# A change to a kernel

A Trainium2 kernel in raw Bass. Each change is traced through the code before it is run; then its result is given, and at the end why.

## The inputs

From the reference program:

~~~python
kernel_name = 'mk_decoder_preln_d4_seqx_r8_e7a077'
~~~

The reference program's inputs, by name, type and shape:

~~~text
x: float32 [8, 256, 128]
ctx_1024: float32 [8, 256, 128]
mask_Bx1xSxS2_ff0: float32 [8, 1, 256, 256]
L0_attn_w_attn: float32 [384, 128]
L0_attn_b_attn: float32 [384]
L0_attn_la_attn: float32 [32, 128]
L0_attn_lb_attn: float32 [384, 32]
L0_attn_w_proj: float32 [128, 128]
L0_attn_b_proj: float32 [128]
L0_attn_la_proj: float32 [32, 128]
L0_attn_lb_proj: float32 [128, 32]
L0_xattn_Wq: float32 [128, 128]
L0_xattn_bq: float32 [128]
L0_xattn_Wk: float32 [128, 128]
L0_xattn_bk: float32 [128]
L0_xattn_Wv: float32 [128, 128]
L0_xattn_bv: float32 [128]
L0_xattn_Wo: float32 [128, 128]
L0_xattn_bo: float32 [128]
L0_ffn_w_gate: int32 [384, 128]
L0_ffn_w_up: int32 [384, 128]
L0_ffn_w_down: int32 [128, 384]
L1_attn_Wq: float32 [128, 128]
L1_attn_Wk: float32 [128, 128]
L1_attn_Wv: float32 [128, 128]
L1_attn_Wo: float32 [128, 128]
L1_xattn_Wgq: float32 [64, 128]
L1_xattn_bgq: float32 [64]
L1_xattn_Wgk: float32 [64, 128]
L1_xattn_bgk: float32 [64]
L1_xattn_w_gate: float32 []
L1_xattn_b_gate: float32 []
L1_xattn_Wh: float32 [128, 128]
L1_xattn_bh: float32 [128]
L1_ffn_gate_w: float32 [8, 128]
L1_ffn_w1: float32 [8, 128, 512]
L1_ffn_w2: float32 [8, 512, 128]
L2_attn_Wq: float32 [128, 128]
L2_attn_Wk: float32 [128, 128]
L2_attn_Wv: float32 [128, 128]
L2_attn_Wo: float32 [128, 128]
L2_xattn_Wq: float32 [128, 128]
L2_xattn_Wk: float32 [128, 128]
L2_xattn_Wv: float32 [128, 128]
L2_ffn_gate_w: float32 [16, 128]
L2_ffn_w1: float32 [16, 128, 256]
L2_ffn_w2: float32 [16, 256, 128]
L3_xattn_wo_w: float32 [128, 128]
L3_xattn_wo_b: float32 [128]
L3_ffn_router_w: float32 [8, 128]
L3_ffn_expert_gate: float32 [8, 128, 256]
L3_ffn_expert_up: float32 [8, 128, 256]
L3_ffn_expert_down: float32 [8, 256, 128]
L3_ffn_shared_gate: float32 [128, 256]
L3_ffn_shared_up: float32 [128, 256]
L3_ffn_shared_down: float32 [256, 128]
~~~

## The kernel

This version passes the check below. Parts that the changes do not touch are left out, as marked.

~~~python
from contextlib import ExitStack
from dataclasses import dataclass
import numpy as np
import concourse.bass as bass
from concourse import mybir
F32 = mybir.dt.float32
BF16 = mybir.dt.bfloat16
I32 = mybir.dt.int32
ALU = mybir.AluOpType
ACT = mybir.ActivationFunctionType
AX = mybir.AxisListType
P = 128
B, S, D = 8, 256, 128
TPB = S // P
NT = B * TPB
H, HD = 16, 8
VW = HD + 1
BIG = -1.0e30
# ... lines 19 to 22 left out
        self.sem, self.n = sem, n
# ... lines 24 to 34 left out
    def step(self, ins):
        ins.then_inc(self.count.sem, 1)
        self.k += 1
        self.eng.wait_ge(self.count.sem, self.count.now(self.b, self.k))
# ... lines 39 to 54 left out
        def sb(name, shape, dt=F32):
            return ctx.enter_context(nc.sbuf_tensor(name, shape, dt))
# ... lines 57 to 65 left out
        self.ident = sb("ident", [P, P])
# ... lines 67 to 72 left out
def layernorm_scales(nc, mem, name, sem):
    with nc.Block() as block:
        @block.scalar
        def _(act):
            act.preload_act_table_set("natural_log_exp_and_others")
            nc.scalar.activation(mem.lnv[:], mem.mv[:, :, 1], ACT.Ln, bias=mem.eps[:]).then_inc(sem, 1)
            act.wait_ge(sem, 1)
            nc.scalar.activation(mem.rstd[:], mem.lnv[:], ACT.Exp, scale=-0.5).then_inc(sem, 1)
# ... lines 81 to 109 left out
def load_and_turn(nc, mem, w, dram):
    with ExitStack() as ctx:
        sems = ctx.enter_context(Semaphores(nc))
        def sb(name, shape, dt=F32):
            return ctx.enter_context(nc.sbuf_tensor(name, shape, dt))
        def sem(name):
            return sems(name)
# ... lines 117 to 133 left out
        loaded, first, casts = sem("weights_loaded"), sem("x_loaded"), sem("dequantized")
# ... lines 135 to 182 left out
        with nc.Block() as block:
            @block.sync
            def _(sp):
                for dst, src in firsts:
                    sp.dma_start(dst, src).then_inc(first, 16)
# ... lines 188 to 192 left out
            def _(pool):
                steps = Chain(pool, Count(built, 0))
                nc.gpsimd.iota(lane[:], pattern=[[0, P]], base=0, channel_multiplier=1).then_inc(lanes, 1)
                for dst in (mem.ident, mem.identb):
                    steps.step(nc.gpsimd.memset(dst[:], 0.0))
                    steps.step(nc.gpsimd.affine_select(out=dst[:], in_=dst[:], compare_op=ALU.not_equal, fill=1.0,
                                                       base=0, pattern=[[-1, P]], channel_multiplier=1))
                steps.step(nc.gpsimd.memset(w["causal"][:], 0.0))
                steps.step(nc.gpsimd.affine_select(out=w["causal"][:], in_=w["causal"][:], compare_op=ALU.is_ge,
                                                   fill=BIG, base=0, pattern=[[-1, P]], channel_multiplier=1))
                steps.step(nc.gpsimd.memset(w["strict"][:], 0.0))
                steps.step(nc.gpsimd.affine_select(out=w["strict"][:], in_=w["strict"][:], compare_op=ALU.is_gt,
                                                   fill=BIG, base=0, pattern=[[1, P]], channel_multiplier=-1))
# ... lines 206 to 213 left out
                steps.step(nc.gpsimd.affine_select(out=tri[half:P, 1, 3 * half:S], in_=tri[half:P, 1, 3 * half:S],
                                                   compare_op=ALU.is_ge, fill=BIG, base=0, pattern=[[-1, half]],
                                                   channel_multiplier=1))
                for dst in (w["sel"][:],):
                    steps.step(nc.gpsimd.memset(dst, 0.0))
                    for off in (0, 32):
                        steps.step(nc.gpsimd.affine_select(out=dst, in_=dst, compare_op=ALU.not_equal, fill=1.0,
                                                           base=-off, pattern=[[-1, H], [0, P]], channel_multiplier=1))
                steps.step(nc.gpsimd.memset(w["rows"][:], 1.0))
                steps.step(nc.gpsimd.affine_select(out=w["rows"][:], in_=w["rows"][:], compare_op=ALU.is_ge, fill=0.0, base=0,
                                                   pattern=[[-HD, H]], channel_multiplier=1))
                steps.step(nc.gpsimd.affine_select(out=w["rows"][:], in_=w["rows"][:], compare_op=ALU.is_ge, fill=0.0,
                                                   base=HD - 1, pattern=[[HD, H]], channel_multiplier=-1))
                steps.step(nc.gpsimd.memset(w["neg_ones"][:], -1.0))
                steps.step(nc.gpsimd.memset(w["neg_tri"][:], -1.0))
                steps.step(nc.gpsimd.affine_select(out=w["neg_tri"][:], in_=w["neg_tri"][:], compare_op=ALU.is_ge,
                                                   fill=0.0, base=0, pattern=[[-1, P]], channel_multiplier=1))
                steps.step(nc.gpsimd.memset(w["ones"][:], 1.0))
                steps.step(nc.gpsimd.memset(w["earlier"][:], 1.0))
                steps.step(nc.gpsimd.affine_select(out=w["earlier"][:], in_=w["earlier"][:], compare_op=ALU.is_gt,
                                                   fill=0.0, base=0, pattern=[[1, P]], channel_multiplier=-1))
                steps.step(nc.gpsimd.memset(mem.ones_row[:], 1.0))
                steps.step(nc.gpsimd.memset(mem.eps[:], EPS))
                steps.step(nc.gpsimd.iota(w["desc_int"][:], pattern=[[-1, 16]], base=16, channel_multiplier=0))
                steps.step(nc.gpsimd.memset(w["nm"][:], 0.0))
                steps.step(nc.gpsimd.memset(w["causal_f"][:], 0.0))
# ... lines 240 to 245 stand in the diff
                pe.wait_ge(built, 4)
                pe.wait_ge(loaded, 16 * len(loads))
                for i, (src, dst) in enumerate(turns):
# ... lines 249 to 254 left out
                    nc.tensor.transpose(psum[i % rings][0:src.shape[1], 0:r], src, mem.ident[0:r, 0:r]).then_inc(turned, 1)
# ... lines 256 to 260 left out
            def _(act):
                for i, (src, dst) in enumerate(turns):
                    if i % 2 == 0:
                        act.wait_ge(turned, i + 1)
                        nc.scalar.copy(dst, psum[i % rings][0:src.shape[1], 0:src.shape[0]]).then_inc(moved_act, 1)
            @block.vector
            def _(dve):
# ... lines 268 to 279 left out
                dve.wait_ge(first, 16)
# ... lines 281 to 284 left out
                for j in range(3):
                    nc.vector.tensor_scalar(ffn_nat[:, j, :], ffn_int[:, j, :], float(np.float32(1.0 / 127.0)), None,
                                            ALU.mult).then_inc(casts, 1)
# ... lines 288 to 325 left out
def multi_head(nc, mem, w, name, *, wq=None, wq_rot=None, wk=None, wk_rot=None, wv=None, wo, bq=None, bk=None, bv=None,
               bo=None, cross=False, lower=True, mask=None, dram_mask=None, scale=1.0, stick=False, relu=False):
    KEYS = (P, S) if lower else (S, S)
    FIRST = (0, P) if lower else (0, 0)
    AT = (0, S)
    WIDTH = S + S - FIRST[1]
    RING, LAG = 4, 3
    QUADS = H // 4
    rope = wq_rot is not None
    with ExitStack() as ctx:
        sems = ctx.enter_context(Semaphores(nc))
        def sb(n, shape, dt=F32):
            return ctx.enter_context(nc.sbuf_tensor(f"{name}_{n}", shape, dt))
# ... lines 339 to 350 left out
        probs = sb("probs", [P, RING, 2 * S])
        rec, y, yT = sb("rec", [P, TPB, H, 1]), sb("y", [P, TPB, D]), sb("yT", [P, S])
# ... lines 353 to 358 left out
        psT, psQ, psK, psO = ps("psT"), ps("psQ"), ps("psK"), ps("psO")
        bank = [ps(f"bank{i}") for i in range(RING)]
        O = psO[:, 0:TPB * H * VW].rearrange("p (t h e) -> p t h e", t=TPB, h=H)
# ... lines 362 to 369 left out
        s_proj, s_q, s_k, s_v = count("projected"), count("q_ready"), count("k_ready", H), count("v_ready")
        s_score, s_max = count("scores_done", H), count("max_done", H)
        s_mturned, s_nm = count("max_turned"), count("neg_max_ready")
        s_logit, s_prob, s_pv = count("logits_done", H), count("probs_ready", H), count("pv_done", H)
        s_y, s_yturned, s_yT, s_out, s_x = (count("y_ready"), count("y_turned"), count("yT_ready"),
# ... lines 375 to 377 left out
        s_z, s_min, s_act, s_ln = count("z_copied", H), count("z_clamped", QUADS), count("exp_done", QUADS), count("ln_done", QUADS)
# ... lines 379 to 381 left out
        with nc.Block() as block:
# ... lines 383 to 571 left out
            def _(act):
# ... lines 573 to 575 left out
                def keep_h(b):
                    act.wait_ge(s_hturned.sem, s_hturned.now(b, 1))
                    nc.scalar.copy(hT[:], pair[0]).then_inc(s_hT.sem, 1)
                def batch(b, final):
                    if wq is not None and not rope:
# ... lines 581 to 584 left out
                        nc.scalar.mul(qT[:], psQ[:, 0:S], scale if stick else 1.0).then_inc(s_q.sem, 1)
                    if stick:
                        for c in range(QUADS):
                            d = soft[:, 4 * c:4 * c + 4, :]
                            act.wait_ge(s_min.sem, s_min.now(b, c + 1))
                            nc.scalar.activation(d, d, ACT.Exp).then_inc(s_act.sem, 1)
                            act.wait_ge(s_act.sem, s_act.now(b, c + 1))
                            nc.scalar.activation(d, d, ACT.Ln, bias=1.0).then_inc(s_ln.sem, 1)
                    if dram_mask is not None:
                        act.wait_ge(s_mt.sem, s_mt.now(b, 1))
                        act.wait_ge(s_sum.sem, s_sum.before(b, H))
                        nc.scalar.copy(mcol[:], psQ[:]).then_inc(s_mcol.sem, 1)
                    for g in range(H):
# ... lines 598 to 600 left out
                        act.wait_ge(s_pv.sem, s_pv.now(b, g - RING + 1))
                        nc.scalar.activation(probs[:, g % RING, 0:WIDTH], src[:, 0:WIDTH], ACT.Exp,
                                             scale=1.0 if stick else scale
# ... lines 604 to 611 left out
                    act.wait_ge(s_out.sem, s_out.before(b, 1))
                    nc.scalar.copy(yT[:], turned_y).then_inc(s_yT.sem, 1)
# ... lines 614 to 616 left out
            def _(dve):
# ... lines 618 to 622 left out
                def keys_and_values(b, steps):
# ... lines 624 to 638 left out
                    dve.wait_ge(s_pv.sem, s_pv.before(b, H))
# ... lines 640 to 645 left out
                    nc.vector.tensor_copy(v[:, :, :, 0:HD], source).then_inc(s_v.sem, 1)
# ... lines 647 to 649 left out
                    for g in range(H):
                        nc.vector.tensor_scalar(kTm[:, g, :], keys, w["rows"][:, g:g + 1], None, ALU.mult).then_inc(s_k.sem, 1)
                def batch(b, final):
                    steps.batch(b)
                    if stick:
                        for c in range(QUADS + 1):
# ... lines 656 to 662 left out
                            if c > 0:
                                dve.wait_ge(s_ln.sem, s_ln.now(b, c))
# ... lines 665 to 697 left out
                    dve.wait_ge(s_pv.sem, s_pv.now(b, H))
                    side = y[:].rearrange("p t (h e) -> p t h e", h=H)
                    if stick:
# ... lines 701 to 703 left out
                        nc.vector.tensor_tensor(side, side, O[:, :, :, 0:HD], ALU.add).then_inc(s_y.sem, 1)
                    else:
                        steps.step(nc.vector.reciprocal(rec[:], O[:, :, :, HD:VW]))
                        dve.wait_ge(s_yturned.sem, s_yturned.before(b, 1))
                        nc.vector.tensor_tensor(side, O[:, :, :, 0:HD], rec[:].to_broadcast([P, TPB, H, HD]),
                                                ALU.mult).then_inc(s_y.sem, 1)
                    if not final and not rope:
                        keys_and_values(b + 1, steps)
                    dve.wait_ge(s_out.sem, s_out.now(b, 1))
# ... lines 713 to 716 left out
                    nc.vector.tensor_tensor(tile2(mem.x, b), tile2(mem.x, b), add, ALU.add).then_inc(s_x.sem, 1)
                    if not final and rope:
                        keys_and_values(b + 1, steps)
                    dve.wait_ge(s_x.sem, s_x.now(b, 1))
# ... lines 721 to 724 left out
                first = Chain(dve, Count(first_chain, 0))
                normalize(nc, mem, dve, first, 0, h).then_inc(s_h.sem, 1)
                keys_and_values(0, first)
# ... lines 728 to 731 left out
    cross: object
    far: object
    scores: tuple
# ... lines 735 to 741 stand in the diff
        sems = ctx.enter_context(Semaphores(nc))
        def sb(n, shape, dt=F32):
            return ctx.enter_context(nc.sbuf_tensor(f"{name}_{n}", shape, dt))
        def ps(n):
            return ctx.enter_context(nc.psum_tensor(f"{name}_{n}", [P, 512], F32))
        def sem(n):
            return sems(f"{name}_{n}")
        h = sb("h", [P, TPB, D])
        hT = sb("hT", [P, 2, S])
# ... lines 751 to 767 stand in the diff
        s_q, s_qT, s_k, s_kT = sem("q_projected"), sem("qT_ready"), sem("k_projected"), sem("kT_ready")
        s_qm, s_km = sem("q_masked"), sem("k_masked")
        s_vp, s_v = sem("v_projected"), sem("v_ready")
# ... lines 771 to 785 stand in the diff
                    for j in range(4):
                        last = nc.gpsimd.tensor_scalar(dst[:, b % 3, j, :], src[:, b % 3, :], w["rows4"][:, j:j + 1], None, ALU.mult)
                    last.then_inc(done, 1)
                def keep_x(b):
                    pool.wait_ge(s_bias_kept, 1)
                    pool.wait_ge(s_h, b + 1)
                    at = mem.x[:, b * TPB:(b + 1) * TPB, :]
                    nc.gpsimd.tensor_tensor(at, at, out_bias[:].unsqueeze(1).to_broadcast([P, TPB, D]), ALU.add).then_inc(s_biased, 1)
                for b in range(B):
                    if rope:
                        pool.wait_ge(s_rq, b + 1)
                        if b >= 3:
                            pool.wait_ge(s_fill, FILLS * (b - 2))
                        nc.gpsimd.tensor_tensor(qT[:, b % 3, :], turned[:, 0, :], turned[:, 1, :], ALU.add).then_inc(s_qT, 1)
                        pool.wait_ge(s_rk, b + 1)
                        if b >= 3:
                            pool.wait_ge(s_lf, FILLS * (b - 2))
                        nc.gpsimd.tensor_tensor(kT[:, b % 3, :], turned[:, 2, :], turned[:, 3, :], ALU.add).then_inc(s_kT, 1)
                    variants(kT, km, b, [(s_kT, b + 1)] + ([(s_fill, FILLS * (b - 2))] if b >= 3 else []), s_km)
                    variants(qT, qm, b, [(s_qT, b + 1)] + ([(s_lf, FILLS * (b - 2))] if b >= 3 else []), s_qm)
                    if biased:
# ... lines 807 to 817 stand in the diff
                        pe.wait_ge(s_rk if rope else s_kT, b)
                    for t in range(TPB):
                        last = nc.tensor.transpose(psM[:, t * P:(t + 1) * P], h[:, t, :], mem.ident[:])
# ... lines 821 to 823 left out
                def queries(b):
                    pe.wait_ge(s_hT, b + 1)
                    nc.tensor.matmul(psM[:, 0:S], wq, hT[:, b % 2, :], start=True, stop=True)
                    if rope:
                        nc.tensor.matmul(psM[:, S:2 * S], wq_rot, hT[:, b % 2, :], start=True, stop=True).then_inc(s_q, 1)
                    else:
                        nc.tensor.matmul(psM[:, S:2 * S], wk, source(b), start=True, stop=True).then_inc(s_q, 1)
                def keys(b):
                    pe.wait_ge(s_rq, b + 1)
# ... lines 833 to 839 stand in the diff
                    if b >= 2:
                        pe.wait_ge(s_nm, b - 1)
                        if b >= 3:
                            pe.wait_ge(s_x, b - 2)
                    pe.wait_ge(s_hT, b + 1)
                    src = source(b)
                    for t in range(TPB):
                        last = nc.tensor.matmul(psN[:, t * P:(t + 1) * P], src[:, t * P:(t + 1) * P], wv, start=True, stop=True)
                    last.then_inc(s_vp, 1)
                def fill(b, r, k):
                    i = FILLS * b + 3 * r + k
# ... lines 851 to 854 left out
                    rows = slice(32 * g, 32 * g + 32)
                    nc.tensor.matmul(psS[i % 2][:], qT[rows, b % 3, t * P:(t + 1) * P], km[rows, b % 3, :, u * P:(u + 1) * P],
                                     start=True, stop=True).then_inc(s_fill, 1)
                def logits(b, r, k):
# ... lines 859 to 861 left out
                    rows = slice(32 * r, 32 * r + 32)
# ... lines 863 to 868 left out
                def shift(b, r, k):
                    rows = slice(32 * r, 32 * r + 32)
# ... lines 871 to 874 left out
                    else:
                        for a in range(4):
                            nc.tensor.matmul(psL[k][:, a * P:(a + 1) * P], w["sel4"][rows, a, :], nm[rows, P:S],
                                             start=False, stop=False, skip_group_check=True)
                def hide(k):
                    if k < 2:
                        at = psL[k][:].rearrange("p (a q) -> p a q", a=2)
                        two = mem.identb[:].unsqueeze(1).to_broadcast([P, 2, P])
                        last = nc.tensor.matmul(at[:, :, 0:P], mask.near, two, start=False, stop=True, skip_group_check=True)
                        if mask.cross is not None:
                            last = nc.tensor.matmul(at[:, :, P:S], mask.cross, two, start=False, stop=True, skip_group_check=True)
                    else:
                        last = nc.tensor.matmul(psL[k][:], mask.far, mem.identb[:].unsqueeze(1).to_broadcast([P, 4, P]),
                                                start=False, stop=True, skip_group_check=True)
                    last.then_inc(s_lf, 1)
                def weigh(b, r):
# ... lines 891 to 904 stand in the diff
                    pe.wait_ge(s_v, min(b + 2, B))
                    if b >= 2:
                        pe.wait_ge(s_x, b - 1)
# ... lines 908 to 926 stand in the diff
                    if rope:
                        keys(b)
                    values(b)
                pe.wait_ge(s_km, 1)
                for r in range(4):
                    for k in range(3):
                        fill(0, r, k)
                turn_max(0)
                for b in range(B):
                    ahead = b + 1 < B
                    for r in range(4):
# ... lines 938 to 948 left out
                        if ahead:
                            fill(b + 1, r, 1)
                        logits(b, r, 2)
                        shift(b, r, 1)
                        if ahead:
                            fill(b + 1, r, 2)
# ... lines 955 to 959 left out
                        elif b > 0:
                            weigh(b - 1, 3)
                        if r == 0 and b + 2 < B:
# ... lines 963 to 969 stand in the diff
                            if b > 0:
                                project(b - 1)
                            if b + 2 < B and rope:
                                keys(b + 2)
                        if r == 3:
                            if b + 2 < B:
                                values(b + 2)
# ... lines 977 to 990 stand in the diff
                        act.wait_ge(s_vp, b - 1)
                    nc.scalar.copy(hT[:, b % 2, :], psM[:, 0:S]).then_inc(s_hT, 1)
                def keep_qk(b):
                    act.wait_ge(s_q, b + 1)
                    if b >= 3:
                        act.wait_ge(s_fill, FILLS * (b - 2))
                        act.wait_ge(s_lf, FILLS * (b - 2))
                        act.wait_ge(s_qm, b - 2)
                        act.wait_ge(s_km, b - 2)
                    for dst, at, bias, done in ((qT, psM[:, 0:S], bq, s_qT), (kT, psM[:, S:2 * S], bk, s_kT)):
                        if bias is None:
# ... lines 1002 to 1012 stand in the diff
                        keep_qk(b)
                for b in range(B):
                    for r in range(4):
                        for k in range(3):
                            i = FILLS * b + 3 * r + k
                            act.wait_ge(s_lf, i + 1)
# ... lines 1019 to 1037 stand in the diff
                    xb = mem.x[:, b * TPB:(b + 1) * TPB, :]
                    mean = mem.mv[:, b * TPB:(b + 1) * TPB, 0:1].to_broadcast([P, TPB, D])
                    rstd = mem.rstd[:, b * TPB:(b + 1) * TPB].unsqueeze(2).to_broadcast([P, TPB, D])
                    steps.step(nc.vector.tensor_tensor(h[:], xb, mean, ALU.subtract))
                    nc.vector.tensor_tensor(h[:], h[:], rstd, ALU.mult).then_inc(s_h, 1)
                def rotate(b):
                    dve.wait_ge(s_q, b + 1)
                    if b >= 1:
                        dve.wait_ge(s_qT, b)
                    nc.vector.tensor_tensor(turned[:, 0:2, :], psM[:].rearrange("p (a s) -> p a s", a=2), w["rope"][:],
                                            ALU.mult).then_inc(s_rq, 1)
                def rotate_keys(b):
                    dve.wait_ge(s_k, b + 1)
                    if b >= 1:
                        dve.wait_ge(s_kT, b)
                    nc.vector.tensor_tensor(turned[:, 2:4, :], psM[:].rearrange("p (a s) -> p a s", a=2), w["rope"][:],
                                            ALU.mult).then_inc(s_rk, 1)
                def keep_v(b):
# ... lines 1056 to 1063 stand in the diff
                    dve.wait_ge(s_fill, i + 1)
                    if k == 0:
                        if b >= 1 and r == 0:
# ... lines 1067 to 1070 left out
                    at = psS[i % 2][:].rearrange("p (j n) -> p j n", j=4)
                    if mask.scores[k] is None:
                        nc.vector.tensor_reduce(dst, at, AX.X, ALU.max).then_inc(s_red, 1)
# ... lines 1074 to 1076 left out
                    steps.step(nc.vector.tensor_tensor(masked[:].rearrange("p (j n) -> p j n", j=4), at,
                                                       mask.scores[k].unsqueeze(1).to_broadcast([P, 4, P]), ALU.add))
                    nc.vector.tensor_reduce(dst, masked[:].rearrange("p (j n) -> p j n", j=4), AX.X, ALU.max).then_inc(s_red, 1)
                def gather_max(b):
                    dve.wait_ge(s_red, FILLS * (b + 1))
                    steps.step(nc.vector.tensor_tensor(mx[:, 1, :, 0:4], part[:, 0, :, :], part[:, 1, :, :], ALU.max))
                    nc.vector.tensor_copy(mx[:, :, :, 4:8], mx[:, :, :, 0:4]).then_inc(s_mx, 1)
                def negate(b):
                    dve.wait_ge(s_mxt, b + 1)
                    steps.step(nc.vector.tensor_scalar(hi[:], psN[:, 0:S], -1.0, None, ALU.mult))
                    steps.step(nc.vector.tensor_scalar(hil[:], hi[:], w["low4"][:, 0:1], None, ALU.mult))
                    if b >= 1:
# ... lines 1089 to 1100 stand in the diff
                    dve.wait_ge(s_out, b + 1)
                    xb = mem.x[:, b * TPB:(b + 1) * TPB, :]
                    nc.vector.tensor_tensor(xb, xb, psN[:, 0:S].rearrange("p (t d) -> p t d", t=TPB), ALU.add).then_inc(s_x, 1)
                    dve.wait_ge(s_x, b + 1)
# ... lines 1105 to 1111 left out
                for b in range(2):
                    next_h(b + 1)
                    if rope:
                        rotate(b)
# ... lines 1116 to 1122 left out
                for b in range(B):
                    ahead = b + 1 < B
                    for r in range(4):
# ... lines 1126 to 1135 stand in the diff
                            if b + 2 < B and rope:
                                rotate_keys(b + 2)
                        if r == 3:
# ... lines 1139 to 1146 left out
                divide(B - 1)
                settle_x(B - 1)
def single_head(nc, mem, w, name, kind):
    gnosis, causal, dilated = kind == "gnosis", kind == "causal", kind == "dilated"
    KEYS = (P, S) if causal else (S, S)
    SC = float(D) ** -0.5
    with ExitStack() as ctx:
        sems = ctx.enter_context(Semaphores(nc))
        def sb(n, shape, dt=F32):
            return ctx.enter_context(nc.sbuf_tensor(f"{name}_{n}", shape, dt))
# ... lines 1157 to 1164 left out
        if gnosis:
            gT, sig, mixed = sb("gT", [GN, 2, S]), sb("tanh", [P, TPB, S]), sb("mixed", [P, TPB, S])
            y, yT = sb("y", [P, TPB, D]), sb("yT", [P, S])
        mx, neg, total, rec = sb("mx", [P, TPB, 1]), sb("neg", [P, TPB]), sb("total", [P, TPB]), sb("rec", [P, TPB])
        e, eT = sb("e", [P, TPB, S]), sb("eT", [P, TPB, S])
        psT, psQ, psV, psS, psG, psE, psO, psY = (ps(n) for n in ("psT", "psQ", "psV", "psS", "psG", "psE", "psO", "psY"))
# ... lines 1171 to 1175 left out
        s_eturned, s_eT, s_pv = count("e_turned"), count("eT_ready"), count("pv_done")
        s_y, s_yturned, s_yT, s_out, s_x = (count(n) for n in ("y_ready", "y_turned", "yT_ready", "out_done", "x_done"))
        chain = count("dve_chain", 8 + 2 * gnosis + dilated)
        layernorm_scales(nc, mem, name, scales)
        with nc.Block() as block:
# ... lines 1181 to 1190 left out
            def _(pe):
# ... lines 1192 to 1217 left out
                def batch(b, final):
# ... lines 1219 to 1225 left out
                    for t in range(TPB):
                        at = psS[:, t * S:t * S + KEYS[t]]
                        last = nc.tensor.matmul(at, qT[:, t * P:(t + 1) * P], kT[:, 0:KEYS[t]], start=True, stop=gnosis,
                                                skip_group_check=True)
# ... lines 1230 to 1258 left out
                    if gnosis:
                        pe.wait_ge(s_y.sem, s_y.before(b, 1))
                    else:
                        pe.wait_ge(s_x.sem, s_x.before(b, 1))
# ... lines 1263 to 1267 left out
                    last.then_inc(s_pv.sem, 1)
                    if not final and dilated:
                        turn(b + 1)
                    if gnosis:
                        pe.wait_ge(s_y.sem, s_y.now(b, 1))
                        pe.wait_ge(s_x.sem, s_x.before(b, 1))
# ... lines 1274 to 1277 left out
                        pe.wait_ge(s_yT.sem, s_yT.now(b, 1))
# ... lines 1279 to 1284 left out
                        last.then_inc(s_out.sem, 1)
# ... lines 1286 to 1295 left out
                def keep_h(b):
                    act.wait_ge(s_hturned.sem, s_hturned.now(b, 1))
                    act.wait_ge(s_score.sem, s_score.before(b, 1))
                    nc.scalar.copy(hT[:], psT[:, 0:S]).then_inc(s_hT.sem, 1)
# ... lines 1300 to 1398 left out
def normalize_and_turn(nc, mem, w, name, hT, h_all=None, router=None):
    with ExitStack() as ctx:
        sems = ctx.enter_context(Semaphores(nc))
        def sb(n, shape, dt=F32):
            return ctx.enter_context(nc.sbuf_tensor(f"{name}_{n}", shape, dt))
# ... lines 1404 to 1406 left out
        psT = ctx.enter_context(nc.psum_tensor(f"{name}_psT", [P, 512], F32))
# ... lines 1408 to 1475 left out
def turn_scaled(nc, mem, w, name, h_all, score, hsT):
    with ExitStack() as ctx:
# ... lines 1478 to 1481 left out
        psT = ctx.enter_context(nc.psum_tensor(f"{name}_psX", [P, 512], F32))
# ... lines 1483 to 1508 left out
def experts(nc, mem, w, name, members, func, gates=None, stats=True):
# ... lines 1510 to 1517 left out
        def sb(n, shape, dt=F32):
            return ctx.enter_context(nc.sbuf_tensor(f"{name}_{n}", shape, dt))
# ... lines 1520 to 1618 left out
def route_expert_choice(nc, mem, w, name, logits, gates, E, keep):
    with ExitStack() as ctx:
        sems = ctx.enter_context(Semaphores(nc))
        def sb(n, shape, dt=F32):
            return ctx.enter_context(nc.sbuf_tensor(f"{name}_{n}", shape, dt))
        def sem(n):
            return sems(f"{name}_{n}")
        R = B * E
        mx, total = sb("mx", [P, NT, 1]), sb("total", [P, NT, 1])
        ex, ready = sb("exp", [P, NT, E]), sb("probs", [P, TPB, B, E])
        rows, left = sb("rows", [R, S]), [sb(f"left{i}", [R, S]) for i in range(2)]
# ... lines 1630 to 1634 left out
        with nc.Block() as block:
            @block.vector
            def _(dve):
# ... lines 1638 to 1649 left out
                at = rows
                for i in range(keep // 8):
                    steps.step(nc.vector.max(best[:], at[:]))
                    steps.step(nc.vector.match_replace(left[i % 2][:], best[:], at[:], -1.0))
                    at = left[i % 2]
# ... lines 1655 to 1660 left out
            def _(act):
                act.wait_ge(chain, 2)
                nc.scalar.activation(ex[:], ex[:], ACT.Exp).then_inc(e_done, 1)
# ... lines 1664 to 1681 left out
def route_top2(nc, mem, w, name, logits, gates, E, capacity):
    with ExitStack() as ctx:
        sems = ctx.enter_context(Semaphores(nc))
        def sb(n, shape, dt=F32):
            return ctx.enter_context(nc.sbuf_tensor(f"{name}_{n}", shape, dt))
        def sem(n):
            return sems(f"{name}_{n}")
        wide = [P, NT, E]
        probs, rest, equal, count = sb("probs", wide), sb("rest", wide), sb("equal", wide), sb("count", wide)
# ... lines 1691 to 1696 left out
        with nc.Block() as block:
            @block.scalar
            def _(act):
                nc.scalar.activation(probs[:], logits[:], ACT.Exp, scale=-1.0).then_inc(e_done, 1)
# ... lines 1701 to 1703 left out
                nc.tensor.matmul(psR[:, 0, :, :], w["earlier"][:], count[:], start=True, stop=True)
# ... lines 1705 to 1729 left out
def route_top1(nc, mem, w, name, logits, gates, score, E):
    with ExitStack() as ctx:
        sems = ctx.enter_context(Semaphores(nc))
        def sb(n, shape, dt=F32):
            return ctx.enter_context(nc.sbuf_tensor(f"{name}_{n}", shape, dt))
        def sem(n):
            return sems(f"{name}_{n}")
        top, key, equal = sb("top", [P, NT, 1]), sb("key", [P, NT, 1]), sb("equal", [P, NT, E])
        chain, e_done = sem("chain"), sem("exp_done")
        with nc.Block() as block:
# ... lines 1740 to 1747 left out
            def _(act):
                act.wait_ge(chain, 1)
                nc.scalar.activation(score[:], top[:, :, 0], ACT.Exp, scale=-1.0).then_inc(e_done, 1)
def decoder(nc, dram, out):
    with ExitStack() as ctx:
        def sb(name, shape, dt=F32):
            return ctx.enter_context(nc.sbuf_tensor(name, shape, dt))
        mem = Mem(nc, ctx)
# ... lines 1756 to 1763 left out
        w["rope"] = sb("rope_cos_sin", [P, 2, S])
# ... lines 1765 to 1774 left out
        w["strict"] = sb("strict", [P, P], BF16)
        w["offset"] = sb("offset", [P, P], I32)
        w["sel"], w["nm"] = sb("sel", [P, H, P], BF16), sb("neg_max", [P, S], BF16)
# ... lines 1778 to 1783 stand in the diff
        w["late"] = ctx.enter_context(nc.semaphore("experts_loaded"))
        load_and_turn(nc, mem, w, dram)
        at, af, tb, tf = w["causal"][:], w["causal_f"][:], w["trinity"], w["trinity_f"]
        causal = Hidden(at, None, at, (af, None, af))
        trinity = Hidden(tb[:, 0, 0:P], tb[:, 1, 0:P], tb[:, 1, P:S], (tf[:, 0, 0:P], tf[:, 1, 0:P], tf[:, 1, P:S]))
        qk = float(HD) ** -0.5
        W0 = w["L0_attn_w_attn"]
        quad_heads(nc, mem, w, "L0a", wq=W0[:, 0:P], wk=W0[:, P:2 * P], wv=W0[:, 2 * P:3 * P], wo=w["L0_attn_w_proj"][:],
                   bq=0, bk=1, bv=2, bo=3, mask=causal, scale=qk)
        quad_heads(nc, mem, w, "L0x", wq=w["L0_xattn_Wq"][:], wk=w["L0_xattn_Wk"][:], wv=w["L0_xattn_Wv"][:],
                   wo=w["L0_xattn_Wo"][:], bq=3, bk=4, bv=5, bo=7, cross=True, mask=trinity, scale=qk)
# ... lines 1795 to 1797 left out
        multi_head(nc, mem, w, "L1a", wq=w["L1_attn_Wq"][:], wk=w["L1_attn_Wk"][:], wv=w["L1_attn_Wv"][:],
                   wo=w["L1_attn_Wo"][:], scale=qk, stick=True)
# ... lines 1800 to 1865 left out
~~~

## The check

Each version is built for the chip and then run in the instruction-level simulator with its race detector on. The run must end, and the outputs must be finite and agree with the reference within bounds. A version can fail by a data race, a semaphore race, a deadlock, NaN or inf, wrong values, a read of memory that it has not written, or a refusal by the build. The simulator fills memory that was never written with NaN and refuses most reads of bytes that still belong to an earlier tile.

## Change 1, to the kernel above

~~~diff
--- before.py
+++ after.py
@@ -240,6 +240,16 @@
                 steps.step(nc.gpsimd.affine_select(out=w["causal_f"][:], in_=w["causal_f"][:], compare_op=ALU.is_ge,
                                                    fill=BIG, base=0, pattern=[[-1, P]], channel_multiplier=1))
                 steps.step(nc.gpsimd.tensor_copy(w["trinity_f"][:], tri[:]))
+                steps.step(nc.gpsimd.memset(w["place"][:], 0.0))
+                for a in range(2):
+                    for r in range(2):
+                        at = w["place"][:, a, :].rearrange("p (j r e) -> p j r e", j=4, r=2)[:, :, r, 0:HD]
+                        steps.step(nc.gpsimd.affine_select(out=at, in_=at, compare_op=ALU.not_equal, fill=1.0, base=-64 * a - 32 * r,
+                                                           pattern=[[-HD, 4], [-1, HD]], channel_multiplier=1))
+                steps.step(nc.gpsimd.memset(w["spread"][:], 0.0))
+                at = w["spread"][:].rearrange("p (i e) -> p i e", e=16)
+                steps.step(nc.gpsimd.affine_select(out=at, in_=at, compare_op=ALU.not_equal, fill=1.0, base=-HD,
+                                                   pattern=[[-16, 8], [0, 16]], channel_multiplier=1))
                 w["built"] = steps.k
             @block.tensor
             def _(pe):
@@ -735,7 +745,7 @@
 def quad_heads(nc, mem, w, name, *, wq, wk, wv, wo, wq_rot=None, wk_rot=None, bq=None, bk=None, bv=None, bo=None,
                cross=False, mask, scale):
     KINDS = ((0, 0), (1, 0), (1, 1))
-    FILLS = 12
+    FILLS, SLOT = 12, 36
     rope = wq_rot is not None
     biased = bo is not None
     with ExitStack() as ctx:
@@ -751,17 +761,18 @@
         qT, kT = sb("qT", [P, 3, S]), sb("kT", [P, 3, S])
         qm, km = sb("qm", [P, 3, 4, S]), sb("km", [P, 3, 4, S])
         turned = sb("roped", [P, 4, S]) if rope else None
-        v = sb("v", [P, 3, TPB, H, VW])
+        v = sb("v", [P, 3, TPB * H * SLOT])
         mx, part = sb("mx", [P, TPB, 4, 32]), sb("mx_part", [P, 2, 4, 4])
         masked = sb("masked", [P, 512])
         hi, hil, nm = sb("max_hi", [P, S], BF16), sb("max_hi_low", [P, S], BF16), sb("neg_max", [P, S], BF16)
         probs = sb("probs", [P, 2, 3, 512])
-        rec, y, yT = sb("rec", [P, TPB, H, 1]), sb("y", [P, TPB, D]), sb("yT", [P, S])
+        raw, rec, yT = sb("raw", [P, 2, S]), sb("rec", [P, 2, S]), sb("yT", [P, 2, S])
+        wo_rows = sb("wo_rows", [P, 2, P])
         out_bias = sb("out_bias", [P, D]) if biased else None
         psS = [ps("psS0"), ps("psS1")]
         psL = [ps("psLA"), ps("psLB"), ps("psLC")]
         psO, psM, psN = ps("psO"), ps("psM"), ps("psN")
-        O = psO[:, 0:TPB * H * VW].rearrange("p (t h e) -> p t h e", t=TPB, h=H)
+        O = psO[:].rearrange("p (a q) -> p a q", a=2)
         scales, consts = sem("scales"), sem("consts")
         s_bias, s_bias_kept, s_biased = sem("bias_row"), sem("bias_kept"), sem("x_biased")
         s_h, s_turn, s_hT = sem("h_ready"), sem("h_turned"), sem("hT_ready")
@@ -771,15 +782,20 @@
         s_fill, s_red = sem("scores_filled"), sem("scores_reduced")
         s_mx, s_mxt, s_nm = sem("max_ready"), sem("max_turned"), sem("neg_max_ready")
         s_lf, s_prob, s_pv = sem("logits_filled"), sem("probs_ready"), sem("pv_done")
-        s_y, s_yt, s_yT, s_out, s_x = sem("y_ready"), sem("y_turned"), sem("yT_ready"), sem("out_done"), sem("x_done")
+        s_raw, s_den, s_ln, s_rec = sem("raw_ready"), sem("sums_spread"), sem("log_ready"), sem("reciprocal_ready")
+        s_yT, s_out, s_x = sem("yT_ready"), sem("out_done"), sem("x_done")
         s_rq, s_rk = sem("q_roped"), sem("k_roped")
         chain = sem("dve_chain")
         layernorm_scales(nc, mem, name, scales)
         with nc.Block() as block:
             @block.gpsimd
             def _(pool):
-                nc.gpsimd.memset(v[:], 1.0).then_inc(consts, 1)
+                nc.gpsimd.memset(v[:], 0.0).then_inc(consts, 1)
                 nc.gpsimd.memset(mx[:], 0.0).then_inc(consts, 1)
+                pool.wait_ge(consts, 2)
+                for i in range(3):
+                    at = v[:, i, :].rearrange("p (g e) -> p g e", e=SLOT)
+                    nc.gpsimd.memset(at[:, :, HD:VW], 1.0).then_inc(consts, 1)
                 def variants(src, dst, b, used, done):
                     for sm, value in used:
                         pool.wait_ge(sm, value)
@@ -807,11 +823,14 @@
                         keep_x(b)
             @block.tensor
             def _(pe):
+                def out_rows():
+                    for a in range(2):
+                        last = nc.tensor.matmul(psN[:, (a + 1) * P:(a + 2) * P], w["place"][:, a, :], wo, start=True, stop=True)
+                    last.then_inc(s_bias, 1)
                 def out_bias_row():
-                    pe.wait_ge(consts, 2)
                     nc.tensor.matmul(psN[:, 0:D], mem.ones_row[0:1, 0:P], mem.bias[0:1, bo, :], start=True, stop=False)
                     nc.tensor.matmul(psN[:, 0:D], w["bias_cols"][:, bv:bv + 1].to_broadcast([P, P]), wo, start=False,
-                                     stop=True).then_inc(s_bias, 1)
+                                     stop=True)
                 def turn(b):
                     pe.wait_ge(s_h, b + 1)
                     if b >= 1:
@@ -833,7 +852,7 @@
                     nc.tensor.matmul(psM[:, 0:S], wk, hT[:, b % 2, :], start=True, stop=True)
                     nc.tensor.matmul(psM[:, S:2 * S], wk_rot, hT[:, b % 2, :], start=True, stop=True).then_inc(s_k, 1)
                 def values(b):
-                    if b == 0 and biased:
+                    if b == 0:
                         pe.wait_ge(s_bias_kept, 1)
                     if b == 1:
                         pe.wait_ge(s_v, 1)
@@ -891,14 +910,21 @@
                     pe.wait_ge(s_prob, FILLS * b + 3 * r + 3)
                     pe.wait_ge(s_v, b + 1)
                     if r == 0 and b >= 1:
-                        pe.wait_ge(s_y, b)
-                    for j in range(4):
-                        g = 4 * r + j
-                        first = probs[:, r % 2, j // 2, (j % 2) * S:(j % 2) * S + S]
-                        low = probs[:, r % 2, 2, j * P:(j + 1) * P]
-                        nc.tensor.matmul(O[:, 0, g, :], first[:, 0:P], v[:, b % 3, 0, g, :], start=True, stop=True)
-                        nc.tensor.matmul(O[:, 1, g, :], first[:, P:S], v[:, b % 3, 0, g, :], start=True, stop=False)
-                        last = nc.tensor.matmul(O[:, 1, g, :], low, v[:, b % 3, 1, g, :], start=False, stop=True)
+                        pe.wait_ge(s_raw, b)
+                    a, odd = divmod(r, 2)
+                    for t in range(TPB):
+                        for j in range(4):
+                            g = 4 * r + j
+                            at = (t * H + g) * SLOT - 16 * odd
+                            rows = slice(32 * j, 32 * j + 32)
+                            if t == 0:
+                                nc.tensor.matmul(O[rows, a, :], v[:, b % 3, at:at + 32],
+                                                 probs[:, r % 2, j // 2, (j % 2) * S:(j % 2) * S + S],
+                                                 start=odd == 0, stop=False, skip_group_check=True)
+                            else:
+                                last = nc.tensor.matmul(O[rows, a, P:S], v[:, b % 3, at:at + 32],
+                                                        probs[:, r % 2, 2, j * P:(j + 1) * P],
+                                                        start=False, stop=odd == 1, skip_group_check=True)
                     last.then_inc(s_pv, 1)
                 def turn_max(b):
                     pe.wait_ge(s_mx, b + 1)
@@ -908,19 +934,22 @@
                     for t in range(TPB):
                         last = nc.tensor.transpose(psN[:, t * P:(t + 1) * P], mx[:, t, :, :].rearrange("p r c -> p (r c)"), mem.ident[:])
                     last.then_inc(s_mxt, 1)
-                def turn_y(b):
-                    pe.wait_ge(s_y, b + 1)
+                def spread_sums(b):
+                    pe.wait_ge(s_raw, b + 1)
                     pe.wait_ge(s_nm, min(b + 2, B))
-                    for t in range(TPB):
-                        last = nc.tensor.transpose(psN[:, t * P:(t + 1) * P], y[:, t, :], mem.ident[:])
-                    last.then_inc(s_yt, 1)
+                    if b >= 1:
+                        pe.wait_ge(s_x, b)
+                    nc.tensor.matmul(psN[:], w["spread"][:], raw[:], start=True, stop=True).then_inc(s_den, 1)
                 def project(b):
                     pe.wait_ge(s_yT, b + 1)
                     for t in range(TPB):
-                        last = nc.tensor.matmul(psN[:, t * P:(t + 1) * P], yT[:, t * P:(t + 1) * P], wo, start=True, stop=True)
+                        for a in range(2):
+                            last = nc.tensor.matmul(psN[:, t * P:(t + 1) * P], yT[:, a, t * P:(t + 1) * P], wo_rows[:, a, :],
+                                                    start=a == 0, stop=a == 1)
                     last.then_inc(s_out, 1)
                 if biased:
                     out_bias_row()
+                out_rows()
                 for b in range(2):
                     turn(b)
                     queries(b)
@@ -963,7 +992,7 @@
                             turn(b + 2)
                         if r == 1:
                             if b > 0:
-                                turn_y(b - 1)
+                                spread_sums(b - 1)
                             if b + 2 < B:
                                 queries(b + 2)
                         if r == 2:
@@ -977,14 +1006,15 @@
                             if ahead:
                                 turn_max(b + 1)
                 weigh(B - 1, 3)
-                turn_y(B - 1)
+                spread_sums(B - 1)
                 project(B - 1)
             @block.scalar
             def _(act):
                 act.preload_act_table_set("natural_log_exp_and_others")
+                act.wait_ge(s_bias, 1)
                 if biased:
-                    act.wait_ge(s_bias, 1)
-                    nc.scalar.copy(out_bias[:], psN[:, 0:D]).then_inc(s_bias_kept, 1)
+                    nc.scalar.copy(out_bias[:], psN[:, 0:D])
+                nc.scalar.copy(wo_rows[:], psN[:, P:3 * P].rearrange("p (a n) -> p a n", a=2)).then_inc(s_bias_kept, 1)
                 def keep_h(b):
                     act.wait_ge(s_turn, b + 1)
                     if b >= 2:
@@ -1002,11 +1032,18 @@
                             nc.scalar.copy(dst[:, b % 3, :], at).then_inc(done, 1)
                         else:
                             nc.scalar.activation(dst[:, b % 3, :], at, ACT.Identity, bias=w["bias_cols"][:, bias:bias + 1]).then_inc(done, 1)
-                def keep_y(b):
-                    act.wait_ge(s_yt, b + 1)
+                def keep_raw(b):
+                    act.wait_ge(s_pv, 4 * (b + 1))
                     if b >= 1:
-                        act.wait_ge(s_out, b)
-                    nc.scalar.copy(yT[:], psN[:, 0:S]).then_inc(s_yT, 1)
+                        act.wait_ge(s_yT, b)
+                    nc.scalar.copy(raw[:], O).then_inc(s_raw, 1)
+                def invert(b):
+                    act.wait_ge(s_den, b + 1)
+                    if b >= 1:
+                        act.wait_ge(s_yT, b)
+                    nc.scalar.activation(rec[:], psN[:].rearrange("p (a q) -> p a q", a=2), ACT.Ln).then_inc(s_ln, 1)
+                    act.wait_ge(s_ln, b + 1)
+                    nc.scalar.activation(rec[:], rec[:], ACT.Exp, scale=-1.0).then_inc(s_rec, 1)
                 for b in range(2):
                     keep_h(b)
                     if not rope:
@@ -1019,19 +1056,23 @@
                             if 4 * b + r >= 2:
                                 act.wait_ge(s_pv, 4 * b + r - 1)
                             nc.scalar.activation(probs[:, r % 2, k, :], psL[k][:], ACT.Exp, scale=scale).then_inc(s_prob, 1)
-                        if r == 0 and b + 2 < B:
-                            keep_h(b + 2)
+                        if r == 0:
+                            if b > 0:
+                                keep_raw(b - 1)
+                            if b + 2 < B:
+                                keep_h(b + 2)
                         if r == 1:
                             if b > 0:
-                                keep_y(b - 1)
+                                invert(b - 1)
                             if b + 2 < B and not rope:
                                 keep_qk(b + 2)
-                keep_y(B - 1)
+                keep_raw(B - 1)
+                invert(B - 1)
             @block.vector
             def _(dve):
                 steps = Chain(dve, Count(chain, 0))
                 dve.wait_ge(scales, 2)
-                dve.wait_ge(consts, 2)
+                dve.wait_ge(consts, 5)
                 def next_h(b):
                     if b >= 1:
                         dve.wait_ge(s_turn, b)
@@ -1056,8 +1097,8 @@
                     dve.wait_ge(s_vp, b + 1)
                     if b >= 3:
                         dve.wait_ge(s_pv, 4 * (b - 2))
-                    nc.vector.tensor_copy(v[:, b % 3, :, :, 0:HD], psN[:, 0:S].rearrange("p (t h e) -> p t h e", t=TPB, h=H)
-                                          ).then_inc(s_v, 1)
+                    nc.vector.tensor_copy(v[:, b % 3, :].rearrange("p (g e) -> p g e", e=SLOT)[:, :, 0:HD],
+                                          psN[:, 0:S].rearrange("p (g e) -> p g e", e=HD)).then_inc(s_v, 1)
                 def reduce(b, r, k):
                     i = FILLS * b + 3 * r + k
                     g = (r + 2) % 4
@@ -1089,12 +1130,10 @@
                         dve.wait_ge(s_lf, FILLS * b)
                     nc.vector.scalar_tensor_tensor(nm[:], psN[:, 0:S], -1.0, hil[:], ALU.mult, ALU.subtract).then_inc(s_nm, 1)
                 def divide(b):
-                    dve.wait_ge(s_pv, 4 * (b + 1))
-                    steps.step(nc.vector.reciprocal(rec[:], O[:, :, :, HD:VW]))
+                    dve.wait_ge(s_rec, b + 1)
                     if b >= 1:
-                        dve.wait_ge(s_yt, b)
-                    nc.vector.tensor_tensor(y[:].rearrange("p t (h e) -> p t h e", h=H), O[:, :, :, 0:HD],
-                                            rec[:].to_broadcast([P, TPB, H, HD]), ALU.mult).then_inc(s_y, 1)
+                        dve.wait_ge(s_out, b)
+                    nc.vector.tensor_tensor(yT[:], raw[:], rec[:], ALU.mult).then_inc(s_yT, 1)
                 def settle_x(b):
                     if biased:
                         dve.wait_ge(s_biased, b + 1)
@@ -1126,10 +1165,11 @@
                         for k in range(3):
                             if ahead:
                                 reduce(b + 1, r, k)
-                        if r == 0 and b > 0:
-                            divide(b - 1)
-                        if r == 1 and b + 2 < B and rope:
-                            rotate(b + 2)
+                        if r == 1:
+                            if b > 0:
+                                divide(b - 1)
+                            if b + 2 < B and rope:
+                                rotate(b + 2)
                         if r == 2:
                             if b > 0:
                                 settle_x(b - 1)
@@ -1778,6 +1818,7 @@
         w["rows"] = sb("head_rows", [P, H])
         w["rows4"], w["low4"], w["sel4"] = sb("quad_rows", [P, 4]), sb("low_rows", [P, 1]), sb("quad_sel", [P, 4, P], BF16)
         w["bias_cols"] = sb("bias_columns", [P, 6])
+        w["place"], w["spread"] = sb("place_rows", [P, 2, P]), sb("spread_sums", [P, P])
         w["causal_f"], w["trinity_f"] = sb("causal_f", [P, P]), sb("trinity_f", [P, TPB, S])
         w["neg_tri"], w["neg_ones"], w["ones"], w["earlier"] = (sb(n, [P, P]) for n in ("neg_tri", "neg_ones", "ones", "earlier"))
         w["desc"], w["desc_int"] = sb("desc", [P, 16]), sb("desc_int", [P, 16], I32)
~~~

### Trace

**Step 1. Hunks in order.**
- load_and_turn, Pool: fills `w["place"]` and `w["spread"]` on the `built` chain.
- quad_heads constants: `SLOT = 36`.
- Buffers: `v` is now 3 × 1152 columns; `raw` and `rec` are [P,2,S], `yT` is [P,2,S], `wo_rows` is new, `y` is gone; `O` is the psO bank as 2 × 256.
- Semaphores: `s_y` and `s_yt` removed; `s_raw, s_den, s_ln, s_rec` added. `consts` now reaches 5.
- PE: `out_rows` added; `out_bias_row` loses its wait and increment; `values(0)` always waits `s_bias_kept`; `weigh` is transposed; `spread_sums` replaces `turn_y`; `project` contracts two halves.
- ACT: `wo_rows` copy, `keep_raw`, `invert`. DVE: `keep_v` view, `divide` moved to r == 1.
- decoder: allocates `place` and `spread`.

**Step 2. Does `place` pick the right rows of `wo`?** Column m = 32j + 16r + e gets 1 where p − 64a − 32r − 8j − e = 0, so p = 8(8a + 4r + j) + e. In `weigh`, g = 4R + j with a, odd = divmod(R, 2), so g = 8a + 4·odd + j: the same head. The view is [P,4,8], matching pattern `[[-HD, 4], [-1, HD]]`. The memset of 0.0 comes first, and each step waits on the chain. `place.T @ wo` puts wo row 8g+e at partition 32j+16·odd+e, with zeros elsewhere.

**Step 3. `spread`.** The 1 lies at p = 8 + 16i for the columns 16i..16i+15, i = 0..7. So output partition m takes raw[16·(m//16)+8]. All 128 columns have exactly one 1, so `Ln` sees no zero provided each such row holds a softmax sum.

**Step 4. `v` slots.** Zeros go everywhere, then 1.0 in column 8 of each of 32 slots, after `pool.wait_ge(consts, 2)`. That makes 2 + 3 = 5 increments, and DVE waits 5 before any `keep_v`. PE no longer waits `consts`; its reads of `v` go through `s_v` and those of `mx` through `s_mx`, both raised by DVE after the 5, so the order carries over. The two matmuls of `out_bias_row` read neither buffer.
`keep_v` maps psN column 8g+e to slot g, column e; both views are [P,32,8].

**Step 5. Window of `weigh`.** Even: at = 36(t·16+g), columns 0..31 of the slot: values 0–7, the one at 8, zeros 9–31. Odd, g = 4: at = 144 − 16 = 128, which is columns 20–35 of slot 3 (zeros), then columns 0–15 of slot 4: values land at rows 16–23 and the one at 24. The last window, t = 1, g = 15, is 1100..1132, inside 1152. The rows with ones are 8 and 24 of each quadrant, exactly the 16i+8 of step 3.

**Step 6. Written bits in psO.** For b = 0: R = 0 issues for each j a `start` over O[32j.., 0, 0:256], clearing the bank in quadrant j only. Then t = 1 adds onto columns 128:256, and R = 1 adds over all of them. R = 2 starts a = 1 in the same bank: could that lose a = 0? The Trainium skill's PSUM page says the flag clears bits, not data, and a = 0 receives no further matmul in this batch. R = 3 adds to a = 1. The next batch's R = 0 starts afresh.
Columns 0:128 never get `stop`, yet that flag has no effect on the hardware by the same page, and `hide` with `mask.cross` None leaves columns unstopped too. `skip_group_check=True` is set.

**Step 7. Legality of those matmuls.** The stationary is [128,32], the moving [128,256] for t = 0 and [128,128] for t = 1, the output starts at partition 0/32/64/96 with 32 rows and 256 or 128 fp32 columns in one bank. The TensorE page allows such column tiles, and all of them use the full row range, so the row-tile collision does not arise. `spread_sums` writes a flat [P,512] from a [P,2,256] operand, the form `hide` has with [P,4,P].

**Step 8. Start-up on psN.** The bias group uses columns 0:128 and closes; `out_rows` then starts 128:256 and 256:384, whose clears leave data alone. `last.then_inc(s_bias, 1)` follows all of them, and PE matmuls complete in order. ACT waits 1, copies `out_bias`, then `wo_rows` with the increment. Pool reads `out_bias` behind `s_bias_kept`: is the first copy covered? ScalarE is strict FIFO, and the increment sits on the later copy of that queue. `values(0)` and every later psN writer stand behind `s_bias_kept`. No cycle: PE reaches `out_rows` without waiting on anything from ACT.

**Step 9. Steady state, b = 3.** PE r = 0 ends with `weigh(2, 3)`, so s_pv = 12. ACT, after its three exps, runs `keep_raw(2)`: s_pv ≥ 12, s_yT ≥ 2 (divide(1) has read `raw`). s_raw = 3. PE r = 1: `weigh(3, 0)` waits s_raw ≥ 3 before overwriting psO.
`spread_sums(2)` waits s_raw 3, s_nm 4 (negate(3) has read psN), s_x 2 (settle_x(1) has read psN). The value of `turn_max(3)` already required `s_v` for the values. `invert(2)`: s_den 3; s_yT 2 protects `rec`; Ln, wait s_ln 3, Exp, s_rec 3. DVE `divide(2)`: s_rec 3, s_out 2 protects `yT`; s_yT 3. `project(2)` at r = 2 waits s_yT 3, which follows the read of psN by Ln. Then settle_x(2) at r == 2, and `values(5)` waits s_x ≥ 3.

**Step 10. Deadlock?** ACT `invert(2)` follows exps of (3,1), which need only logits issued before `spread_sums`. DVE's `divide(2)` follows reduce(4,1,·), whose fills come earlier in PE's r = 1. After `spread_sums`, PE proceeds to `queries(5)`, which waits s_hT 6 from ACT r = 0; `rotate` and `keep_qk` come after it on their queues. `keep_h` now follows `keep_raw`, which needs only `weigh(2, 3)`, placed before `turn(5)`.
First trip b = 0 skips all of these. Last: spread_sums(7) waits s_raw 8, s_nm min(9, 8) = 8, s_x 7 (settle_x(6) at b = 7, r = 2); ACT ends with keep_raw(7) and invert(7), DVE with divide(7) and settle_x(7). All counts are met.

**Step 11. Values.** exp(−ln(sum)) is the reciprocal to within small table errors; both functions share the preloaded set. Padding rows are 0 times a finite `rec`, times zero rows of `wo_rows`. `project` adds a = 0 and a = 1 within one t before the next start.

**Step 12. Names and space.** No printed line still uses `y`, `s_y` or `s_yt` in quad_heads. SBUF grows by roughly 17 KiB per partition, mostly `v`; the full total cannot be formed from the printed lines. Lines of `turn`, `logits` and DVE's r == 3 part are left out and are not guessed at.

**Step 13. Weighing.** No fault was found. The riskiest new access is the Ln read of all psN between `spread_sums` and `project`; it is closed by `pe.wait_ge(s_yT, b + 1)` behind s_rec. Remaining doubt lies in the unseen space total and builder rules for column-tiled fp32 outputs. The forecast is that this version passes.

Verdict before the run: it passes the check (chance of passing: 85 in 100).

### Result

The version passed the check. It also gave the right result on a Trainium2 chip.

## Why change 1 passed

A near version failed with a data race:

~~~text
PsumBankConflict: PSUM bank conflict (core 0): PE WRITE(L0a_psN) and the earlier DVE READ(L0a_psN) both use PSUM bank 7, partitions 0-31, and nothing orders them: the earlier instruction is DVE instruction #346 and engine PE is only synchronized with DVE instructions through #345.
Prior Instruction I-3015 : DVE TensorTensor wait:S[L0a_out_done]>=7 out=[dt.float32@x_resid_set+1536:[[2048, 128], [1, 256]]] in=[dt.float32@x_resid_set+1536:[[2048, 128], [1, 256]], dt.float32@L0a_psN_set:[[512, 128], [1, 256]]] op=AluOpType.add  update:S[L0a_x_done]++1
[cut]
~~~

From that version to this one:

~~~diff
--- before.py
+++ after.py
@@ -938,4 +938,6 @@
                     pe.wait_ge(s_raw, b + 1)
                     pe.wait_ge(s_nm, min(b + 2, B))
+                    if b >= 1:
+                        pe.wait_ge(s_x, b)
                     nc.tensor.matmul(psN[:], w["spread"][:], raw[:], start=True, stop=True).then_inc(s_den, 1)
                 def project(b):
~~~

The easiest break is psN in the tail. `spread_sums(7)` runs after the loop and overwrites the bank that `settle_x(6)`, at b = 7, r == 2, reads on DVE. The replaced `turn_y` waited `s_y` 8, raised by `divide(7)`, which follows `settle_x(6)` and its `dve.wait_ge(s_x, b + 1)`. Now `divide` waits `s_rec`, so it comes after `spread_sums` and cannot order it.

Without the added lines, `spread_sums(7)` waits `s_raw` 8 and `s_nm` 8. `keep_raw(7)` brings in only `s_yT` 7, raised by `divide(6)` before `settle_x(6)`. `turn_max(7)` gave `s_x` 6. Nothing gives 7.

The message fits: I-3015 waits `L0a_out_done` >= 7 and writes at +1536 = 6 × 256, so it is `settle_x(6)`. Its PE writer is very likely `spread_sums(7)`; the message prints no PE id. `pe.wait_ge(s_x, b)` with b = 7 orders the pair.

Rule: two engines may not use one PSUM bank and quadrant unordered (the Trainium skill's PSUM page and the message). In earlier batches `turn_max(b + 1)` already waits `s_x` >= b, enough for `spread_sums(b)`. Both the check and the chip run passed.

The trace in hindsight. The forecast was right. Step 10 decided it: "s_x 7 (settle_x(6) at b = 7, r = 2)" is exactly the wait the near version lacks. Step 13 ranked a different psN access as riskiest.

Step 10 has three false phrases. "`keep_raw`, which needs only `weigh(2, 3)`" omits `act.wait_ge(s_yT, b)`, here 2, which `divide(1)` raised a batch earlier. The exps of (3,1) "need only logits" omits `act.wait_ge(s_pv, 4 * b + r - 1)`, here 12, from `weigh(2, 3)`. Neither makes a cycle. "First trip b = 0 skips all of these" is true only of the stages under `if b > 0`: `turn(2)`, `keep_h(2)` and `queries(2)` run in that trip. Step 9's "PE r = 0 ends with `weigh(2, 3)`" is also inexact, since `turn(5)` follows it there.

The space and builder doubts of steps 12 and 13 are settled by the build; the growth recounts to 16,896 bytes. Step 12 rested on left-out lines, and said so.

To carry over. When a PE stage that rewrites a shared PSUM bank loses a wait on a DVE semaphore, check in the last trip, where look-ahead work stops, which remaining wait still covers DVE's previous read of that bank.
